# A change to a kernel

A Trainium2 kernel in raw Bass. Each change is traced through the code before it is run; then its result is given, and at the end why.

## The inputs

From the reference program:

~~~python
kernel_name = 'mk_sandwich_d1_jaxref_r8_1c7572'
~~~

The reference program's inputs, by name, type and shape:

~~~text
L0_attn_hidden_states: float32 [2, 1024, 128]
L0_attn_W_basis: float32 [64, 128]
L0_attn_W_v: float32 [128, 128]
L0_attn_b_v: float32 [128]
L0_attn_W_o: float32 [128, 128]
L0_attn_b_o: float32 [128]
L0_ffn_gate_w: float32 [64, 128]
L0_ffn_gate_bias: float32 [64]
L0_ffn_Wg: float32 [64, 88, 128]
L0_ffn_Wu: float32 [64, 88, 128]
L0_ffn_Wd: float32 [64, 128, 88]
L0_ffn_Sg: float32 [176, 128]
L0_ffn_Su: float32 [176, 128]
L0_ffn_Sd: float32 [128, 176]
~~~

## The kernel

This version passes the check below. Parts that the changes do not touch are left out, as marked.

~~~python
from contextlib import ExitStack
import numpy as np
import concourse.bass as bass
from concourse import mybir
F32 = mybir.dt.float32
F32R = mybir.dt.float32r
BF16 = mybir.dt.bfloat16
I32 = mybir.dt.int32
U32 = mybir.dt.uint32
ACT = mybir.ActivationFunctionType
ALU = mybir.AluOpType
AX = mybir.AxisListType
P = 128
# ... lines 14 to 23 left out
def build(nc, x, w_basis_t, w_v, b_v, w_o_t, b_o, gate_w_t, gate_bias, w_experts, w_shared_up,
# ... lines 25 to 28 left out
    QUADS = TILES // 4
    QPB = seq // 512
    TPB = seq // P
    ROUNDS, SETS = w_experts.shape[0], w_experts.shape[1]
    SHARED, _, TWO_S = w_shared_up.shape
    SROWS = TWO_S // 2
# ... lines 35 to 38 left out
    E = EXPERTS
# ... lines 40 to 43 left out
    ST = 4 * len(SPARSE)
    CHOSEN = TOP_GROUPS * GE // 4
    HID = ROUNDS * PACK
    UNIT_TILES = 2
    PAIR_TILES = (ST * P * CHOSEN + E * (P - 1)) // P
    BURST = -(-PAIR_TILES // UNIT_TILES)
    PAIR_TILES = BURST * UNIT_TILES
    BURST_AFTER = 4
    assert CHOSEN == 8 and PAIR_TILES <= P
# ... lines 53 to 56 left out
    pair_x = nc.dram_tensor("pair_x", [PAIR_TILES * P, C], F32, kind="Internal").ap()
    pair_y = nc.dram_tensor("pair_y", [PAIR_TILES * P, C], F32, kind="Internal").ap()
    with ExitStack() as ctx:
# ... lines 60 to 62 left out
        def sb(name, shape, dt=F32):
            return ctx.enter_context(nc.sbuf_tensor(name, shape, dt))
        def sem(name):
            return ctx.enter_context(nc.semaphore(name))
        ps = ctx.enter_context(nc.psum_tensor("ps", [P, 8, 512], F32))
# ... lines 68 to 84 left out
        hid = sb("hid", [P, 4, 512])
# ... lines 86 to 90 left out
        w_raw = sb("w_raw", [P, 2 * SETS, 3 * P])
# ... lines 92 to 154 left out
        sh_raw = sb_early("sh_raw", [P, SHARED, 3 * P])
        sh_hi = sb_early("sh_hi", [P, SHARED, 2 * P], F32R)
        sh_lo = sb_early("sh_lo", [P, SHARED, 2 * P], F32R)
        zero = sb_early("zero", [P, 8 * C])
        marks = sb_early("marks", [P, ST, E], BF16)
        before = sb_early("before", [P, P], BF16)
        ones = sb_early("ones", [P, P], BF16)
        tile_before = sb_early("tile_before", [E, E], BF16)
        through = sb_early("through", [E, E], BF16)
        factor = sb_early("factor", [E, 2], BF16)
        tile_no = sb_early("tile_no", [E, P])
        tile_start = sb_early("tile_start", [E, ST])
        over = sb_early("over", [E, ST])
        tiles_of = sb_early("tiles_of", [E, 1], BF16)
        passed = sb_early("passed", [E, P], BF16)
# ... lines 170 to 175 stand in the diff
        pair_in = sb_during("pair_in", [P, 4, 4, C])
        pair_xt = sb_during("pair_xt", [P, 2, 2 * P])
        pair_g = sb_during("pair_g", [P, 2, UNIT_TILES, HID])
        pair_h = sb_during("pair_h", [P, 2, UNIT_TILES, HID])
        pair_ht = sb_during("pair_ht", [HID, 2, 2 * P])
        pair_out = sb_during("pair_out", [P, 4, UNIT_TILES, C])
        during.close()
        picked = sb("picked", [P, 3, CHOSEN, C])
        total = sb("total", [P, 2, C])
        s_x = [sem(f"x_loaded{q}") for q in range(QUADS)]
        s_x0 = [sem(f"x_tile_loaded{t}") for t in range(4)]
        s_wb = sem("basis_loaded")
        s_wvl = sem("value_weights_loaded")
        s_bol = sem("out_bias_loaded")
        s_gwl = sem("gate_weights_loaded")
# ... lines 191 to 235 left out
        s_rtp = sem("route_t_psum")
        s_rthi = sem("route_t_hi_ready")
        s_rt = sem("route_t_ready")
        s_rwp = sem("route_w_psum")
        s_rw = sem("route_w_ready")
        s_wl = [sem(f"expert_w_loaded{k}") for k in range(2 * SETS)]
        s_shl = sem("shared_w_loaded")
        s_gap = sem("shared_gap_cleared")
        s_shhi = sem("shared_hi_ready")
        s_shlo = sem("shared_lo_ready")
        s_whi = sem("w_hi_ready")
        s_wlo0 = sem("first_w_lo_ready")
        s_wlo = sem("w_lo_ready")
        s_gate = sem("gate_psum")
        s_up = sem("up_psum")
# ... lines 251 to 256 stand in the diff
        s_eps = sem("eps_column_made")
        s_dev = sem("deviation_ready")
        s_yvar = sem("y_variance_ready")
        s_wc = sem("last_down_weights_centered")
        s_y = sem("y_ready")
        s_out = sem("out_stored")
        s_zero = sem("zero_made")
        s_fill = sem("pairs_cleared")
        s_tri = sem("rank_constants_made")
        s_mark = sem("choices_marked")
        s_cnt = sem("counts_psum")
        s_tiles = sem("tiles_counted")
        s_rank = sem("ranks_psum")
        s_slots = sem("slots_ready")
        s_place = sem("places_ready")
# ... lines 272 to 274 left out
        s_tab = sem("unit_table_ready")
# ... lines 276 to 292 left out
        s_half = sem("pairs_halved")
        s_red = sem("pairs_summed")
        s_wgt = sem("pairs_weighed")
        s_pw = sem("pair_weights_ready")
        s_fvar = sem("sparse_variance_ready")
        s_frstd = sem("sparse_rstd_ready")
        s_fy = sem("sparse_y_ready")
        def stage(name):
            if name[0] in "ACNT" and len(name) == 3:
                return name[0], int(name[1]), int(name[2])
            return name[0], int(name[1:]), 0
        def stages(names):
            return [stage(name) for name in names.split()]
        PE_ORDER = stages(
            "P0 Q0 K0 A00 V0 P1 A01 A02 T00 Q1 A03 T02 C00 C01 T04 T06 A10 C02 C03 A11 P2 T10 "
            "V1 A12 A13 T11 Q2 T12 T13 C10 C11 P3 T14 A20 V2 Q3 T15 T16 A21 T17 C12 C13 T20 "
# ... lines 309 to 315 stand in the diff
            "T12 T13 Q2 C11 P3 A13 T14 T15 Q3 T16 T17 Y0 A20 A21 C13 R1 E0 T20 A22 R2 F0 A23 "
            "L0 L1 T22 T24 A30 T26 C21 A31 T30 C23 T31 Y1 T32 T33 A32 E1 T34 F1 T35 A33 C31 Z0 "
            "T36 T37 Y2 C33 Z1 E2 F2 Y3 O0 Z2 E3 F3 Z3 R3 G2 Z4 O1 Z5 Z6 N20 N21 Z7 Z8 G3 Z9 "
            "Z10 N30 N31 Z11 Z12 Z13 R4 Z14 R5 Z15 R6 "
        )
        DVE_ORDER = stages(
            "S0 P0 S1 B0 B1 Q0 K0 A00 V0 A01 A02 S2 A03 Q1 A10 S3 A11 A12 V1 A13 U0 Q2 A20 X0 "
            "V2 A21 Q3 A22 A23 U1 V3 X1 A30 F0 A31 H0 A32 J0 I0 L0 O0 U2 M0 A33 X2 F1 H1 J1 Z0 "
            "I1 L1 O1 Z1 U3 X3 M1 F2 H2 Y0 Z2 J2 F3 I2 O2 M2 Y1 Z3 G2 H3 J3 Z4 Y2 Z5 I3 O3 "
            "M3 Y3 Z6 Z7 Z8 G3 Z9 Z10 Z11 Z12 Z13 R4 Z14 R5 Z15 R6 "
        )
        POOL_ORDER = stages(
            "B0 S1 P1 S2 P2 S3 D0 K0 P3 X0 R0 D1 R1 R2 F0 X1 L0 L1 E0 J0 D2 M0 F1 X2 J1 E1 D3 "
            "X3 F2 M1 E2 J2 R3 F3 M2 E3 I0 J3 I1 M3 "
            + " ".join(f"I{n}" for n in range(2, 32))
        )
# ... lines 332 to 341 left out
        def rows_before(q, r):
            mine = rows_bank(q, r)
            own = range(mine, mine + 1 + q % QPB)
            found = [k for k, (p, n) in enumerate(ROWS[:4 * q + r])
                     if rows_bank(p, n) in own or rows_bank(p, n) + p % QPB in own]
# ... lines 347 to 354 left out
        def turn_bank(q, n):
            return 6 if TURNS.index((q, n)) % 2 == 0 else 0
# ... lines 357 to 363 left out
        FIRST = [(q, c, False) for q in range(QUADS) for c in range(SHARED)]
        FIRST += [(q, c, True) for q in DENSE for c in range(SETS)]
        FIRST_STEPS = len(FIRST)
        SHARED_STEPS = QUADS * SHARED
        def weighted(s):
            if s >= FIRST_STEPS:
                return s - (SHARED_STEPS - 1)
            return sum(routed for _, _, routed in FIRST[:s + 1])
        def ups_through(s):
            if s >= FIRST_STEPS:
                return s + 1 - QUADS
            return sum(not is_rest(k) for k in range(s + 1))
        def is_rest(s):
            return s < FIRST_STEPS and FIRST[s][1:] == (1, False)
        def is_routed(s):
            return s >= FIRST_STEPS or FIRST[s][2]
        STEPS0 = SHARED_STEPS
# ... lines 381 to 386 stand in the diff
        WIDE_LAG = 3
        LAST_S = ALL_STEPS - PER_ROUND
        def up_banks(s):
            if WIDE_FROM <= s < LAST_S:
                return ((4, 5), (2, 3), (1, 6))[(s - WIDE_FROM) % 3]
            return ((4, 5), (2, 3))[s % 2]
        def last_in_banks(s):
            return next((t for t in range(s - 1, -1, -1) if up_banks(t) == up_banks(s)), None)
        LAST = [(q, c, 0, 512 if q == DENSE[0] else 256)
                for pair in ((0, 1), (2, 3)) for q in DENSE for c in pair]
        LAST += [(DENSE[1], c, 256, 256) for c in range(SETS)]
        UNITS = [(q, 0, 4) for q in DENSE[:-1]] + [(DENSE[-1], lo, 2) for lo in (0, 2)]
        def unit_step(u):
            return (5, 7, 11)[u]
        def unit_bank(u):
            return (1, 0, 7)[u]
        PE_TAIL = stages(
            "Z0 D0 Z1 D1 Z2 D2 Z3 D3 Z4 D4 Z5 D5 Z6 D6 Z7 D7 Z8 T0 D8 Z9 D9 Z10 D10 Z11 D11 T1 "
            "D12 T2 D13 "
# ... lines 406 to 413 left out
        def acc_bank(q):
            return (6, 7, 0, 7)[q]
        def pair_bank(u):
            return (1, 6)[u % 2]
        def step_of(r, k):
            return r * PER_ROUND + STEPS0 + k
        def raw_of(r, c):
            return (r * SETS + c) % (2 * SETS)
        def quad_of(k):
            return DENSE[k % 2]
        def last_user(n):
            r, c = n // SETS, n % SETS
            if r == 0:
                return max(s for s in range(FIRST_STEPS) if FIRST[s][1:] == (c, True))
            return step_of(r, 2 * c + 1)
        def later(s, n):
            return s >= n
        def wait_w_lo(engine, n):
            if n < SETS:
                engine.wait_ge(s_wlo0, n + 1)
            else:
                engine.wait_ge(s_wlo, n + 1 - SETS)
        def x_parts(q):
            if q in SPARSE:
                return xs_hi, xs_lo, 512 * q
            return x_hi, x_lo, 512 * dense_at(q)
        ROUND_STEPS = [(r, k) for r in range(1, ROUNDS - 1) for k in range(PER_ROUND)]
        WEIGH_AT = {(BURST_AFTER + 1) * PER_ROUND + 7 + 5 * t: t for t in range(ST - 1)}
        HALVE_AT = {at + 1: t for at, t in WEIGH_AT.items()}
# ... lines 443 to 448 stand in the diff
            for n in range(2):
                sp.dma_start(x_sb[:, n, :], x_tiles[:, n, :]).then_inc(s_x0[n], 16)
            for half in range(2):
                sp.dma_start(wb_sb[:, R * half:R * half + R], w_basis_t).then_inc(s_wb, 16)
            def load_quad(q):
                sp.dma_start(x_sb[:, 4 * q:4 * q + 4, :],
                             x_tiles[:, 4 * q:4 * q + 4, :]).then_inc(s_x[q], 16)
            load_quad(1)
            sp.dma_start(gw_sb[:], gate_w_t).then_inc(s_gwl, 16)
            sp.dma_start(gb_sb[:], gate_bias.to_broadcast([P, E])).then_inc(s_gwl, 16)
            load_quad(2)
            load_quad(3)
            own = P - SROWS
            ups = [w_shared_up[c].rearrange("h (g n) -> h g n", g=2) for c in range(SHARED)]
            full = sh_raw[:, 0, 0:WD].rearrange("p (g n) -> p g n", g=2)
            sp.dma_start(full[:, :, 0:SROWS], ups[0]).then_inc(s_shl, 16)
            sp.dma_start(full[:, :, SROWS:P], ups[1][:, :, 0:own]).then_inc(s_shl, 16)
            sp.dma_start(sh_raw[0:SROWS, 0, WD:WD + P], w_shared_down[0]).then_inc(s_shl, 16)
            sp.dma_start(sh_raw[SROWS:P, 0, WD:WD + P],
                         w_shared_down[1, 0:own]).then_inc(s_shl, 16)
            sp.dma_start(sh_raw[:, 1, 0:REST], ups[1][:, 1, own:SROWS]).then_inc(s_shl, 16)
            sp.dma_start(sh_raw[:, 1, GATE_AT:GATE_AT + REST],
                         ups[1][:, 0, own:SROWS]).then_inc(s_shl, 16)
            sp.dma_start(sh_raw[0:REST, 1, WD:WD + P],
                         w_shared_down[1, own:SROWS]).then_inc(s_shl, 16)
            for n in range(2 * SETS):
                sp.dma_start(w_raw[:, n, :], w_experts[n // SETS, n % SETS]).then_inc(s_wl[n], 16)
            sp.wait_ge(s_zero, 1)
            for n in range(PAIR_TILES // 8):
                sp.dma_start(pair_x[8 * P * n:8 * P * n + 8 * P].rearrange("(p a) c -> p (a c)", a=8),
                             zero[:]).then_inc(s_fill, 16)
            def late_weights():
                for r in range(ROUNDS):
                    for c in range(0, SETS, 2):
                        yield (gu_w[:, r, WD * c:WD * c + 2 * WD].rearrange("p (c n) -> p c n", c=2),
                               w_experts[r, c:c + 2, :, 0:WD].rearrange("c h n -> h c n"))
                for k in range(PACK):
                    for c in range(0, SETS, 2):
                        e = PER_CHUNK * c
                        rows = w_experts[:, c:c + 2, :, WD:WD + P].rearrange(
# ... lines 489 to 505 left out
            def reload(n):
# ... lines 507 to 509 left out
                sp.wait_ge(s_down, last_user(old) + 1)
                sp.dma_start(w_raw[:, n % (2 * SETS), :], w_experts[n // SETS, n % SETS]
                             ).then_inc(s_wl[n % (2 * SETS)], 16)
            BEFORE = (BURST_AFTER + 3) * SETS
            for n in range(2 * SETS, BEFORE):
# ... lines 515 to 521 left out
                if n == 2 * SETS:
                    sp.wait_ge(s_fill, 16 * (PAIR_TILES // 8))
                    sp.wait_ge(s_rw, SETS * len(DENSE))
                    sp.wait_ge(s_tab, 1)
# ... lines 526 to 529 left out
            for u in range(BURST):
                g = (u + 9) // 2
                if u % 2 == 1 and g < PAIR_TILES // 4:
# ... lines 533 to 548 left out
        def _(pool):
# ... lines 550 to 568 left out
            g.tensor_scalar(center[:], ident[:], 1.0 / C, None, ALU.subtract).then_inc(s_center, 1)
# ... lines 570 to 602 left out
            def scatter(n):
                t, half = n // 4, n % 4
                if n == 0:
                    pool.wait_ge(s_fill, 16 * (PAIR_TILES // 8))
# ... lines 607 to 625 left out
            def inv_sqrt_sparse(t):
                pool.wait_ge(s_fvar, t + 1)
                own = slice(t % 2, t % 2 + 1)
                link(g.tensor_scalar(f_var[:, own], f_mv[:, t % 2, 1:2], EPS, None, ALU.add))
                g.tensor_tensor(f_rstd[:, own], f_var[:, own], minus_half[:, 0:1],
                                ALU.pow).then_inc(s_frstd, 1)
            def low_part(q):
# ... lines 633 to 635 left out
                g.tensor_tensor(lo[:, at:at + 512], x2_t[:, :], hi[:, at:at + 512],
                                ALU.subtract).then_inc(s_xlo, 1)
            def inv_sqrt(n, k, shifted=False):
                if n:
                    pool.wait_ge(s_rstd, n)
                if n < len(NORMS):
                    pool.wait_ge(s_var, VARIANCES.index(NORMS[n]) + 1)
# ... lines 643 to 653 left out
            def inv_sqrt_att(q):
                pool.wait_ge(s_rstd, NORMS.index(("D", q)))
# ... lines 656 to 660 left out
            def split_lo(c):
                pool.wait_ge(s_whi, c + 1)
                g.tensor_tensor(w_lo[:, c, :], w_raw[:, c, 0:WD], w_hi[:, c, :],
                                ALU.subtract).then_inc(s_wlo0, 1)
            def norm_x(q):
                n = NORMS.index(("S", q))
# ... lines 667 to 669 left out
                for t in range(4):
                    ins = g.tensor_scalar(xn[:, q % 2, t, :], x_sb[:, 4 * q + t, :],
                                          mv[:, q % 2, t, 0:1], rstd[:, q % 2, t:t + 1],
                                          ALU.subtract, ALU.mult)
# ... lines 674 to 703 left out
            for what, q, _ in POOL_ORDER:
                if what in "SX":
                    inv_sqrt(NORMS.index((what, q)), buffer_of(what, q), what == "X")
# ... lines 707 to 713 left out
                    scatter(q)
                elif what == "P":
                    norm_x(q)
                elif what == "M":
                    write_route(q)
                elif what == "F":
                    add_bias(q)
                elif what == "J":
                    mask_groups(q)
                elif what == "L":
                    pool.wait_ge(s_shhi, q + 1)
                    n = WD if q == 0 else GATE_AT + REST
                    g.tensor_tensor(sh_lo[:, q, 0:n], sh_raw[:, q, 0:n], sh_hi[:, q, 0:n],
                                    ALU.subtract).then_inc(s_shlo, 1)
                elif what == "R":
# ... lines 729 to 734 stand in the diff
                gather(t)
            for t in range(ST - 2, ST):
                inv_sqrt_sparse(t)
            for what, k, _ in POOL_TAIL:
                if what == "Y":
                    inv_sqrt(len(NORMS) + k, 2 + k % 2)
        @block.scalar
        def _(act):
            a = nc.scalar
            def keep_xn_t(q):
                act.wait_ge(s_xn_tp, q + 1)
                if q >= 2:
                    act.wait_ge(s_lat, q - 1)
                    act.wait_ge(s_vp, q - 1)
                a.copy(xn_t[:, q % 2, :], ps[:, 0, :]).then_inc(s_xn_t, 1)
            def keep_latent(q):
                own = slice(512 * q, 512 * q + 512)
                act.wait_ge(s_lat, q + 1)
                a.copy(lat_hi[:, own], ps[:, 1, :]).then_inc(s_lhi, 1)
                act.wait_ge(s_lhi, q + 1)
                a.activation(lat_hl[0:R, own], lat_hi[0:R, own], ACT.Identity,
# ... lines 756 to 762 left out
            def norm_x1(q):
                if q >= 1:
                    act.wait_ge(s_x2p, q)
                scale(NORMS.index(("X", q)), 2 + q % 2, lambda t: x1_sb[:, 4 * q + t, :],
                      lambda t: normed(q, t)).then_inc(s_xn2, 1)
            def keep_att(q, h):
# ... lines 769 to 776 left out
                a.copy(att[:, q % 2, 2 * h:2 * h + 2, :], bank[:, :, 0:C]).then_inc(s_att, 1)
# ... lines 778 to 787 left out
            def keep_turn(q, n):
                act.wait_ge(s_etp, TURNS.index((q, n)) + 1)
# ... lines 790 to 792 left out
                a.copy(dst, src).then_inc(s_eta, 1)
            def expert_input(q):
# ... lines 795 to 798 left out
                a.copy(x2_t[:, :], ps[:, 0, :]).then_inc(s_x2, 1)
                hi, _, at = x_parts(q)
                a.copy(hi[:, at:at + 512], ps[:, 0, :]).then_inc(s_xhi, 1)
# ... lines 802 to 807 left out
            def route_hi(q):
                act.wait_ge(s_rtp, dense_at(q) + 1)
                if dense_at(q) >= 1:
                    act.wait_ge(s_rwp, SETS * dense_at(q))
                a.copy(route_t[:], ps[:, 1, :]).then_inc(s_rthi, 1)
            def keep_route(q, h):
                for g in (2 * h, 2 * h + 1):
                    at = 512 * dense_at(q)
                    n = SETS * dense_at(q) + g
                    act.wait_ge(s_rwp, n + 1)
                    a.copy(route_w[:, g, at:at + 512],
                           ps[:, 2 + n % 2, :]).then_inc(s_rw, 1)
            def split_hi(n):
                c = n % SETS
                load = n % (2 * SETS)
                act.wait_ge(s_wl[load], 16 * (n // (2 * SETS) + 1))
# ... lines 824 to 829 stand in the diff
                if is_routed(s):
                    a.activation(bank, bank, ACT.Silu).then_inc(s_gated, 1)
                    return
                if later(s, 2):
                    act.wait_ge(s_hid, s - 1)
                if is_rest(s):
                    a.activation(gated[0:REST, k % 2, :], ps[GATE_AT:GATE_AT + REST, up_banks(s)[0], :],
                                 ACT.Silu).then_inc(s_gated, 1)
                else:
                    a.activation(gated[:, k % 2, :], bank, ACT.Silu).then_inc(s_gated, 1)
            def keep_pair_x(u):
                act.wait_ge(s_pxp, u + 1)
                if u >= 2:
                    act.wait_ge(s_pgu, u - 1)
                a.copy(pair_xt[:, u % 2, :], ps[:, 4, 0:2 * P]
                       ).then_inc(s_px, 1)
# ... lines 846 to 851 left out
            def keep_pair_y(u):
# ... lines 853 to 855 left out
                a.copy(pair_out[:, u % 4].rearrange("p t c -> p (t c)"),
# ... lines 857 to 869 left out
            for what, q, n in ACT_ORDER:
# ... lines 871 to 874 left out
                elif what == "K":
                    act.wait_ge(s_wvop, 1)
                    a.copy(wvo_sb[:], ps[:, 7, 0:C]).then_inc(s_wvo, 1)
# ... lines 878 to 893 left out
                elif what == "L":
# ... lines 895 to 897 left out
                    n = WD if q == 0 else GATE_AT + REST
                    a.copy(sh_hi[:, q, 0:n], sh_raw[:, q, 0:n]).then_inc(s_shhi, 1)
# ... lines 900 to 903 left out
                elif what == "O":
                    act.wait_ge(s_down, SHARED * q + SHARED)
                    a.copy(y_t[:, q, :], ps[:, acc_bank(q), :]).then_inc(s_ysh, 1)
# ... lines 907 to 912 left out
                    ins = a.activation(picked[:, b, k, :], picked[:, b, k, :], ACT.Copy,
                                       scale=pair_w[:, t, k:k + 1])
                ins.then_inc(s_wgt, 1)
            def turned_shared(q):
                act.wait_ge(s_yshp, q + 1)
                a.copy(shared_y[:, 4 * q:4 * q + 4, :].rearrange("p t c -> p (t c)"),
                       ps[:, 6, :]).then_inc(s_ysht, 1)
            def burst():
                keep_pair_x(0)
                keep_pair_x(1)
                for i in range(-1, BURST + 1):
                    if 2 <= i + 2 < BURST:
                        keep_pair_x(i + 2)
                    if i + 1 < BURST:
                        pair_gate(i + 1)
                    if i >= 1:
# ... lines 929 to 934 stand in the diff
                    split_hi(r * SETS + 3 + k // 2)
                if (r, k) == (BURST_AFTER, PER_ROUND - 1):
                    burst()
                at = r * PER_ROUND + k
                if at in WEIGH_AT:
                    weigh_pairs(WEIGH_AT[at])
            for what, k, _ in ACT_TAIL:
                if what == "Z":
                    gate(k, LAST_S + k, w=LAST[k][3])
                elif what == "R":
                    split_hi((ROUNDS - 1) * SETS + k)
                elif what == "K":
                    weigh_pairs(k)
                elif what == "P":
                    act.wait_ge(s_eps, 1)
                    a.activation(deviation[:, 0, 2:3], eps_col[:], ACT.Sqrt)
# ... lines 951 to 960 left out
                elif what == "O":
                    act.wait_ge(s_down, LAST_S + unit_step(k) + 1)
                    a.copy(y_t[:, k, :], ps[:, acc_bank(DENSE[k]), :]).then_inc(s_yt, 1)
        @block.vector
        def _(dve):
# ... lines 966 to 986 left out
            def latent_lo(q):
                own = slice(512 * q, 512 * q + 512)
                dve.wait_ge(s_lhi, q + 1)
                link(v.tensor_tensor(lat_lo[:, own], ps[:, 1, :], lat_hi[:, own], ALU.subtract))
                v.tensor_scalar(lat_hl[R:2 * R, own], lat_lo[R:2 * R, own], SCALE, None,
# ... lines 992 to 1000 left out
            def norm_x0():
# ... lines 1002 to 1004 left out
                for t in range(4):
                    ins = v.tensor_scalar(xn[:, 0, t, :], x_sb[:, t, :], mv[:, 0, t, 0:1],
                                          rstd[:, 0, t:t + 1], ALU.subtract, ALU.mult)
                    ins.then_inc(s_xn0, 1)
            def add_attention(q):
                k = 2 + q % 2
                dve.wait_ge(s_rstd, NORMS.index(("D", q)) + 1)
# ... lines 1012 to 1017 left out
            tt = v.tensor_tensor
            def route_lo(q):
                dve.wait_ge(s_rthi, dense_at(q) + 1)
                low = route_t[E:P, :]
                tt(low, ps[E:P, 1, :], low, ALU.subtract).then_inc(s_rt, 1)
            def sigmoid_of_tanh(q):
                dve.wait_ge(s_sc, q + 1)
                own = scores[:, q % 2]
                v.tensor_scalar(own, own, 0.5, 0.5, ALU.mult, ALU.add).then_inc(s_sig, 1)
            def score_groups(q):
# ... lines 1028 to 1032 left out
                tt(high[:], grp[:, :, 0:4], grp[:, :, 4:8], ALU.max)
                link(tt(low[:], grp[:, :, 0:4], grp[:, :, 4:8], ALU.min))
                tt(pair_sum[:, :, 0:4], high[:], low[:], ALU.add)
                tt(pair_sum[:, :, 4:7], high[:, :, 0:3], high[:, :, 1:4], ALU.add)
                tt(pair_sum[:, :, 7:9], high[:, :, 0:2], high[:, :, 2:4], ALU.add)
                link(tt(pair_sum[:, :, 9:10], high[:, :, 0:1], high[:, :, 3:4], ALU.add))
                link(v.tensor_reduce(group_score[:, :, :].rearrange("p t g -> p (t g)"),
                                     pair_sum[:], AX.X, ALU.max))
            def choose_groups(q):
# ... lines 1042 to 1051 left out
                tt(group_in[:], group_left[:], group_score[:], ALU.not_equal).then_inc(s_gin, 1)
# ... lines 1053 to 1069 left out
            def center_rows(n):
# ... lines 1071 to 1074 left out
                v.tensor_scalar(rows[:], rows[:], wo_mean[:, n, 0:1], None,
                                ALU.subtract).then_inc((s_woc, s_boc)[n], 1)
# ... lines 1077 to 1083 left out
            def weigh(k, s, q, group, lo=0, w=512):
                dve.wait_ge(s_up, ups_through(s))
                if later(s, 2):
                    dve.wait_ge(s_hid, s - 1)
# ... lines 1088 to 1090 left out
            def hidden(k, s, w=512):
                dve.wait_ge(s_upw, weighted(s))
                dve.wait_ge(s_gated, s + 1)
                if later(s, DEEP):
                    dve.wait_ge(s_down, s - (DEEP - 1))
                v.tensor_tensor(hid[:, s % DEEP, 0:w], ps[:, up_banks(s)[0], 0:w], up_w[:, k % 2, 0:w],
                                ALU.mult).then_inc(s_hid, 1)
# ... lines 1098 to 1120 left out
            def keep_units():
                dve.wait_ge(s_unit, 1)
                gate, down = [ps[0:1, 6, P * i:P * i + PAIR_TILES].rearrange("p (u t) -> p u t", t=UNIT_TILES)
# ... lines 1124 to 1127 left out
                v.tensor_copy(unit_at[:, 2:, 1, :], down).then_inc(s_tab, 1)
            def pair_weights(i):
                t = i // 3
                if i == 0:
                    dve.wait_ge(s_route, len(SPARSE))
                if i % 3 == 0:
                    link(tt(found[:], place[:, t, :].unsqueeze(1).to_broadcast([P, CHOSEN, E]),
                            chosen[:, t, :].unsqueeze(2).to_broadcast([P, CHOSEN, E]), ALU.is_equal))
                elif i % 3 == 1:
                    link(tt(found[:], found[:],
                            weights[:, t, :].unsqueeze(1).to_broadcast([P, CHOSEN, E]), ALU.mult))
                else:
                    link(v.tensor_reduce(pair_w[:, t, :], found[:], AX.X, ALU.add))
                if i + 1 == 3 * ST:
                    v.tensor_scalar(pair_w[:], pair_w[:], ROUTED_SCALE, None,
                                    ALU.mult).then_inc(s_pw, 1)
            def split_lo(n):
                c = n % SETS
                dve.wait_ge(s_whi, n + 1)
# ... lines 1147 to 1152 stand in the diff
                    dve.wait_ge(s_php, u - 1)
                bank = ps[:, 2 + u % 2, :].rearrange("p (t n) -> p t n", t=UNIT_TILES)
                tt(pair_h[:, u % 2], bank[:, :, HID:2 * HID], pair_g[:, u % 2],
                   ALU.mult).then_inc(s_ph, 1)
            def keep_pair_h(u):
                dve.wait_ge(s_php, u + 1)
                if u >= 2:
                    dve.wait_ge(s_pdn, u - 1)
                v.tensor_copy(pair_ht[:, u % 2, :],
                              ps[0:HID, 5, 0:2 * P]).then_inc(s_pht, 1)
            def burst():
                pair_hidden(0)
                for i in range(BURST):
                    keep_pair_h(i)
                    if i + 1 < BURST:
                        pair_hidden(i + 1)
                    if i % 2 == 1 and 3 <= i < 3 + 6 * ST:
                        pair_weights(i // 2 - 1)
            def halve(t):
                b = t % 3
                dve.wait_ge(s_wgt, t + 1)
                tt(picked[:, b, 0:4], picked[:, b, 0:4], picked[:, b, 4:8],
                   ALU.add).then_inc(s_half, 1)
            def sum_pairs(t):
                b, own = t % 3, t % 2
# ... lines 1178 to 1180 left out
                link(tt(picked[:, b, 0:2], picked[:, b, 0:2], picked[:, b, 2:4], ALU.add))
                tt(total[:, own, :], picked[:, b, 0], picked[:, b, 1], ALU.add).then_inc(s_red, 1)
            def moments(t):
                own = t % 2
# ... lines 1185 to 1187 left out
                link(tt(total[:, own, :], total[:, own, :], shared_y[:, t, :], ALU.add))
                link(v.bn_stats(f_stats[:, own, :], total[:, own, :]))
                v.bn_aggr(f_mv[:, own, :], f_stats[:, own, :]).then_inc(s_fvar, 1)
            def finish(t):
                own = t % 2
                dve.wait_ge(s_frstd, t + 1)
                link(v.tensor_scalar(total[:, own, :], total[:, own, :], f_mv[:, own, 0:1],
                                     f_rstd[:, own:own + 1], ALU.subtract, ALU.mult))
                tt(x_sb[:, t, :], total[:, own, :], x1_sb[:, t, :], ALU.add).then_inc(s_fy, 1)
            for what, q, n in DVE_ORDER:
# ... lines 1198 to 1210 left out
                elif what == "K":
                    dve.wait_ge(s_wvop, 2)
                    dve.wait_ge(s_boc, 1)
                    tt(bo_sb[:], bo_sb[:], ps[:, 6, 0:C], ALU.add).then_inc(s_bias, 1)
# ... lines 1215 to 1246 left out
                elif what == "Z":
                    rows = REST if is_rest(q) else P
                    bank = up_banks(q)[0 if is_rest(q) else 1]
                    dve.wait_ge(s_gated, q + 1)
                    dve.wait_ge(s_up, ups_through(q))
                    if q >= DEEP:
                        dve.wait_ge(s_down, q - (DEEP - 1))
                    tt(hid[0:rows, q % DEEP, :], gated[0:rows, q % 2, :], ps[0:rows, bank, :],
                       ALU.mult).then_inc(s_hid, 1)
                elif what == "L":
                    mark(q)
                elif what == "Y":
                    (count_tiles, give_slots, find_passed, keep_units)[q]()
                elif what == "R":
                    split_lo(q)
            for r, k in ROUND_STEPS:
# ... lines 1263 to 1268 stand in the diff
                    burst()
                at = r * PER_ROUND + k
                if at in HALVE_AT:
                    halve(HALVE_AT[at])
                if at in SUM_AT:
                    sum_pairs(SUM_AT[at])
                if at in MOMENTS_AT:
                    moments(MOMENTS_AT[at])
                if at in FINISH_AT:
                    finish(FINISH_AT[at])
            for what, k, _ in DVE_TAIL:
                if what == "Z":
                    q, c, lo, w = LAST[k]
                    weigh(k, LAST_S + k, q, c, lo, w)
                    hidden(k, LAST_S + k, w)
# ... lines 1284 to 1293 left out
                elif what == "C":
                    load = (ROUNDS * SETS - 1) % (2 * SETS)
                    dve.wait_ge(s_wl[load], 16 * len(range(load, ROUNDS * SETS, 2 * SETS)))
                    rows = w_raw[:, load, WD:WD + P]
                    link(v.bn_stats(wc_stats[:], rows))
                    link(v.bn_aggr(wc_mean[:], wc_stats[:]))
                    v.tensor_scalar(wc[:], rows, wc_mean[:, 0:1], None,
                                    ALU.subtract).then_inc(s_wc, 1)
                elif what == "O":
                    dve.wait_ge(s_down, LAST_S + unit_step(k))
                    dve.wait_ge(s_yt, k)
                    rest = y_t[:, dense_at(DENSE[1]), 256:512]
                    tt(rest, ps[:, 6, 0:256], rest, ALU.add).then_inc(s_yt, 1)
# ... lines 1307 to 1329 left out
        def _(pe):
# ... lines 1331 to 1346 left out
            def wait_turn(q, n):
                pe.wait_ge(s_eta, TURNS.index((q, n)) + 1)
# ... lines 1349 to 1371 left out
            def banks23_free(at):
                st = banks23_user(at)
                if st and st[0] == "Z":
                    pe.wait_ge(s_hid, st[1] + 1)
# ... lines 1376 to 1394 left out
            def score_rows(q, r, at):
# ... lines 1396 to 1405 left out
                own = lat_hl[:, 512 * q + P * r:512 * q + P * r + P]
                for lo in range(0, P * i + P, 512):
# ... lines 1408 to 1410 left out
                    t_.matmul(o[:, 0:w], own, lat_hi[:, keys], start=True, stop=False)
                    mm = t_.matmul(o[:, 0:w], own, lat_lo[:, keys], start=False, stop=True)
# ... lines 1413 to 1415 left out
            def turn_exp(q, n, at):
                k = 4 * q + n // 2
                m = TURNS.index((q, n))
# ... lines 1419 to 1478 left out
            def products(out_, hi, lo, mhi, mlo, start, stop):
                t_.matmul(out_, hi, mhi, start=start, stop=False)
                t_.matmul(out_, hi, mlo, start=False, stop=False)
                return t_.matmul(out_, lo, mhi, start=False, stop=stop)
            def gate_up(k, s, q, whi, wlo, lo=0, w=512):
# ... lines 1484 to 1486 left out
                if last_in_banks(s) is not None:
                    pe.wait_ge(s_hid, last_in_banks(s) + 1)
                if s == WIDE_FROM + 2:
                    pe.wait_ge(s_po, BURST)
                products(ps[:, gate_at, 0:w], whi[:, 0:P], wlo[:, 0:P], mhi[:, cols],
                         mlo[:, cols], True, True).then_inc(s_gate, 1)
                products(ps[:, up_at, 0:w], whi[:, P:WD], wlo[:, P:WD],
                         mhi[:, cols], mlo[:, cols], True, True).then_inc(s_up, 1)
            def rest_gate_up(s, q):
# ... lines 1496 to 1498 left out
                if later(s, 2):
                    pe.wait_ge(s_hid, s - 1)
                products(ps[0:n, up_banks(s)[0], :], sh_hi[:, 1, 0:n], sh_lo[:, 1, 0:n],
                         mhi[:, cols], mlo[:, cols], True, True).then_inc(s_gate, 1)
            def down(s, q, weights_, n, start=False, stop=False, lo=0, w=512):
                pe.wait_ge(s_hid, s + 1)
                t_.matmul(ps[:, acc_bank(q) if lo == 0 else 6, 0:w], weights_[0:n, WD:WD + P],
                          hid[0:n, s % DEEP, 0:w], start=start, stop=stop).then_inc(s_down, 1)
            def last_down(s):
                pe.wait_ge(s_wc, 1)
                pe.wait_ge(s_hid, s + 1)
                for t in range(2):
                    own = slice(P * t, P * t + P)
                    mm = t_.matmul(ps[:, unit_bank(len(UNITS) - 1), own], hid[:, s % DEEP, own], wc[:],
# ... lines 1513 to 1533 left out
            def first_down(s):
# ... lines 1535 to 1546 left out
                raw = w_raw[:, c, :] if routed else sh_raw[:, c, :]
# ... lines 1548 to 1578 left out
            def turn_shared(q):
                if q == 0:
                    pe.wait_ge(s_tab, 1)
# ... lines 1582 to 1643 left out
            def pair_gate_up(u, at):
# ... lines 1645 to 1647 left out
                for t in range(UNIT_TILES):
                    first = nc.s_assert_within(
                        at[t], min_val=0, max_val=WD * (SETS - 1) + PACK * (PER_CHUNK - 1),
                        skip_runtime_bounds_check_because="63 rows of 0 or 1, times 8 or 136")
                    own = gu_w[:, :, bass.ds(first, WD)].rearrange("p r (h n) -> p h r n", h=2)
                    mm = t_.matmul(ps[:, 2 + u % 2, 256 * t:256 * t + 2 * HID],
                                   pair_xt[:, u % 2, P * t:P * t + P],
                                   own[:, :, :, 0:PACK],
# ... lines 1656 to 1658 left out
                pe.wait_ge(s_ph, u + 1)
                if u >= 1:
                    pe.wait_ge(s_pht, u)
                for t in range(UNIT_TILES):
                    mm = t_.transpose(ps[0:HID, 5, P * t:P * t + P],
                                      pair_h[:, u % 2, t, :], ident[:])
                mm.then_inc(s_php, 1)
            def pair_down(u, at):
                pe.wait_ge(s_pht, u + 1)
                if u < 2:
                    pe.wait_ge(s_ysht, len(SPARSE))
                else:
                    pe.wait_ge(s_po, u - 1)
                rows = down_w[:, :, :].rearrange("k e h -> k (e h)")
                for t in range(UNIT_TILES):
                    mm = t_.matmul(ps[:, pair_bank(u), P * t:P * t + P],
# ... lines 1675 to 1683 stand in the diff
            def burst(lagged):
                pe.wait_ge(s_hid, lagged[0] + 1)
                turn_pairs(0)
                turn_pairs(1)
                for s in lagged:
                    dense_down(s)
                for b in range(3):
                    pe.wait_ge(s_late[b], 16 * len(range(b, 2 * ROUNDS + 2 * PACK, 3)))
                pe.wait_ge(s_tab, 1)
                pair_gate_up(0, unit_offsets(0)[0])
                for i in range(BURST + 1):
                    gate_at, down_at = unit_offsets(i + 1)
                    if i + 2 < BURST:
                        turn_pairs(i + 2)
                    if i + 1 < BURST:
                        pair_gate_up(i + 1, gate_at)
                    if i < BURST:
                        turn_pair_hidden(i)
                    if i >= 1:
                        pair_down(i - 1, down_at)
                pe.wait_ge(s_px, BURST)
                pe.wait_ge(s_pht, BURST)
# ... lines 1706 to 1712 stand in the diff
                gate_up(k, s, quad_of(k), w_hi[:, c, :], w_lo[:, c, :])
                if not after:
                    dense_down(s - lag)
# ... lines 1716 to 1722 stand in the diff
                    q, c, lo, w = LAST[k]
                    if q == DENSE[0]:
                        wait_w_lo(pe, (ROUNDS - 1) * SETS + c)
                    gate_up(k, LAST_S + k, q, w_hi[:, c, :], w_lo[:, c, :], lo, w)
                elif what == "D":
                    kd = k - LAG
                    if kd == len(LAST) - 1:
                        last_down(LAST_S + kd)
                    elif kd < 0:
                        dense_down(LAST_S + kd)
                    else:
                        q, c, lo, w = LAST[kd]
                        if lo and c == 0:
                            pe.wait_ge(s_po, BURST)
                        down(LAST_S + kd, q, w_raw[:, raw_of(ROUNDS - 1, c), :], P, start=(lo > 0 and c == 0),
# ... lines 1738 to 1750 left out
def kernel(L0_attn_hidden_states, L0_attn_W_basis, L0_attn_W_v, L0_attn_b_v, L0_attn_W_o,
# ... lines 1752 to 1755 left out
    E, I, H = L0_ffn_Wg.shape
# ... lines 1757 to 1784 left out
~~~

## The check

Each version is built for the chip and then run in the instruction-level simulator with its race detector on. The run must end, and the outputs must be finite and agree with the reference within bounds. A version can fail by a data race, a semaphore race, a deadlock, NaN or inf, wrong values, a read of memory that it has not written, or a refusal by the build. The simulator fills memory that was never written with NaN and refuses most reads of bytes that still belong to an earlier tile.

## Change 1, to the kernel above

~~~diff
--- before.py
+++ after.py
@@ -170,6 +170,10 @@
         early.close()
         gu_w = sb("gu_w", [P, ROUNDS, SETS * 2 * P + P])
         down_w = sb("down_w", [HID, E, C])
+        hid_hi = sb("hid_hi", [P, 2, 512], F32R)
+        hid_lo = sb("hid_lo", [P, 2, 512], F32R)
+        down_hi = sb("down_hi", [P, 4, P], F32R)
+        down_lo = sb("down_lo", [P, 4, P], F32R)
         during = ExitStack()
         def sb_during(name, shape):
             return during.enter_context(nc.sbuf_tensor(name, shape, F32))
@@ -251,6 +255,10 @@
         s_gated = sem("gated_ready")
         s_upw = sem("up_weighted")
         s_hid = sem("hidden_ready")
+        s_hhi = sem("hidden_hi_ready")
+        s_hlo = [sem(f"hidden_lo_ready{b}") for b in range(2)]
+        s_dhi = sem("down_hi_ready")
+        s_dlo = sem("down_lo_ready")
         s_down = sem("down_done")
         s_yt = sem("y_t_ready")
         s_yp = sem("y_psum")
@@ -309,7 +317,7 @@
             "A22 A23 E0 V3 F0 T22 A30 C20 T24 A31 T26 C21 T30 A32 T31 C22 C23 T32 T33 C30 A33 "
             "E1 T34 F1 T35 C31 T36 Z0 T37 C32 C33 Z1 D0 E2 F2 D1 Z2 X0 E3 F3 Z3 X1 D2 G2 Z4 X2 D3 "
             "Z5 D4 Z6 N20 X3 D5 N21 Z7 Z8 D6 G3 Z9 D7 Z10 D8 N30 D9 N31 Z11 Z12 D10 Z13 D11 "
-            "Z14 D12 Z15 D13 "
+            "Z14 D12 Z15 "
         )
         ACT_ORDER = stages(
             "P0 Q0 K0 A00 P1 A01 T00 Q1 T02 A02 A03 C01 T04 T06 A10 R0 C03 A11 T10 P2 T11 A12 "
@@ -381,6 +389,7 @@
         PER_ROUND = len(DENSE) * SETS
         ALL_STEPS = STEPS0 + ROUNDS * PER_ROUND
         LAG = 2
+        EARLY_LAG = 3
         DEEP = 4
         WD = 2 * P
         WIDE_FROM = (BURST_AFTER + 1) * PER_ROUND + STEPS0
@@ -443,6 +452,23 @@
         SUM_AT = {at + 2: t for at, t in WEIGH_AT.items()}
         MOMENTS_AT = {at + 3: t for at, t in WEIGH_AT.items()}
         FINISH_AT = {at + 5: t for at, t in WEIGH_AT.items()}
+        LOW_BY = {(r, c): "DVE" for r in (1, 2, 3) for c in (1, 3)} | {(4, c): "POOL" for c in range(SETS - 1)}
+        SPLIT_SETS = sorted(LOW_BY)
+        SPLIT_STEPS = [(r, 2 * c + h) for r, c in SPLIT_SETS for h in range(2)]
+        def split_at(r, k):
+            return SPLIT_STEPS.index((r, k)) if (r, k) in SPLIT_STEPS else None
+        def split_set(n):
+            own = (n // SETS, n % SETS)
+            return SPLIT_SETS.index(own) if own in LOW_BY else None
+        def split_step(s):
+            return split_at((s - STEPS0) // PER_ROUND, (s - STEPS0) % PER_ROUND)
+        def low_makers(i):
+            r, k = SPLIT_STEPS[i]
+            return LOW_BY[r, k // 2]
+        def lower_behind(engine, r, k):
+            s = step_of(r, k) - 1
+            i = split_step(s) if s >= FIRST_STEPS else None
+            return i if i is not None and low_makers(i) == engine else None
         block = ctx.enter_context(nc.Block())
         @block.sync
         def _(sp):
@@ -729,6 +755,16 @@
                     split_lo(q)
                 elif what == "E":
                     low_part(q)
+            def hidden_lo(i):
+                s = step_of(*SPLIT_STEPS[i])
+                pool.wait_ge(s_hhi, i + 1)
+                if i >= 2:
+                    pool.wait_ge(s_down, step_of(*SPLIT_STEPS[i - 2]) + 1)
+                g.tensor_tensor(hid_lo[:, i % 2, :], hid[:, s % DEEP, :], hid_hi[:, i % 2, :],
+                                ALU.subtract).then_inc(s_hlo[i % 2], 1)
+            for i in range(len(SPLIT_STEPS)):
+                if low_makers(i) == "POOL":
+                    hidden_lo(i)
             for b in range(4):
                 pool.wait_ge(s_ps[b], 16 * (BURST // 4))
             for t in range(ST):
@@ -824,6 +860,23 @@
                 if n >= SETS:
                     act.wait_ge(s_up, ups_through(last_user(n - SETS)))
                 a.copy(w_hi[:, c, :], w_raw[:, load, 0:WD]).then_inc(s_whi, 1)
+                j = split_set(n)
+                if j is not None:
+                    if j == 0:
+                        act.wait_ge(s_tab, 1)
+                        act.wait_ge(s_fill, 16 * (PAIR_TILES // 8))
+                        act.wait_ge(s_down, SHARED_STEPS)
+                    else:
+                        act.wait_ge(s_dhi, j)
+                    if j >= 4:
+                        act.wait_ge(s_down, step_of(SPLIT_SETS[j - 4][0], 2 * SPLIT_SETS[j - 4][1] + 1) + 1)
+                    a.copy(down_hi[:, j % 4, :], w_raw[:, load, WD:WD + P]).then_inc(s_dhi, 1)
+            def hidden_hi(i):
+                s = step_of(*SPLIT_STEPS[i])
+                act.wait_ge(s_hid, s + 1)
+                if i >= 2:
+                    act.wait_ge(s_down, step_of(*SPLIT_STEPS[i - 2]) + 1)
+                a.copy(hid_hi[:, i % 2, :], hid[:, s % DEEP, :]).then_inc(s_hhi, 1)
             def gate(k, s, w=512):
                 act.wait_ge(s_gate, s + 1)
                 bank = ps[:, up_banks(s)[0], 0:w]
@@ -929,6 +982,8 @@
                         keep_pair_y(i - 1)
             for r, k in ROUND_STEPS:
                 gate(k, step_of(r, k))
+                if step_of(r, k) > FIRST_STEPS and split_step(step_of(r, k) - 1) is not None:
+                    hidden_hi(split_step(step_of(r, k) - 1))
                 if (r, k) in ((1, 0), (1, 4)):
                     turned_shared(k // 4)
                 if k % 2 == 1:
@@ -1147,6 +1202,20 @@
                 dve.wait_ge(s_up, ups_through(last_user(n - SETS)))
                 tt(w_lo[:, c, :], w_raw[:, n % (2 * SETS), 0:WD], w_hi[:, c, :],
                    ALU.subtract).then_inc(s_wlo, 1)
+                j = split_set(n)
+                if j is not None:
+                    dve.wait_ge(s_dhi, j + 1)
+                    if j >= 4:
+                        dve.wait_ge(s_down, step_of(SPLIT_SETS[j - 4][0], 2 * SPLIT_SETS[j - 4][1] + 1) + 1)
+                    tt(down_lo[:, j % 4, :], w_raw[:, n % (2 * SETS), WD:WD + P], down_hi[:, j % 4, :],
+                       ALU.subtract).then_inc(s_dlo, 1)
+            def hidden_lo(i):
+                s = step_of(*SPLIT_STEPS[i])
+                dve.wait_ge(s_hhi, i + 1)
+                if i >= 2:
+                    dve.wait_ge(s_down, step_of(*SPLIT_STEPS[i - 2]) + 1)
+                tt(hid_lo[:, i % 2, :], hid[:, s % DEEP, :], hid_hi[:, i % 2, :],
+                   ALU.subtract).then_inc(s_hlo[i % 2], 1)
             def pair_hidden(u):
                 dve.wait_ge(s_pg, u + 1)
                 if u >= 2:
@@ -1263,6 +1332,8 @@
                 s = step_of(r, k)
                 weigh(k, s, quad_of(k), k // 2)
                 hidden(k, s)
+                if lower_behind("DVE", r, k) is not None:
+                    hidden_lo(lower_behind("DVE", r, k))
                 if k % 2 == 1:
                     split_lo(r * SETS + 3 + k // 2)
                 if (r, k) == (BURST_AFTER, PER_ROUND - 1):
@@ -1675,9 +1746,19 @@
                                    pair_ht[:, u % 2, P * t:P * t + P], rows[:, bass.ds(at[t], C)],
                                    start=True, stop=True)
                 mm.then_inc(s_pdn, 1)
+            def split_down(s, i):
+                j = split_set(s_set(s))
+                pe.wait_ge(s_dlo, j + 1)
+                pe.wait_ge(s_hlo[i % 2], i // 2 + 1)
+                products(ps[:, acc_bank(quad_of(s % PER_ROUND)), :], down_hi[:, j % 4, :], down_lo[:, j % 4, :],
+                         hid_hi[:, i % 2, :], hid_lo[:, i % 2, :], False, False).then_inc(s_down, 1)
+            def s_set(s):
+                return (s - STEPS0) // PER_ROUND * SETS + (s - STEPS0) % PER_ROUND // 2
             def dense_down(s):
                 if s < FIRST_STEPS:
                     first_down(s)
+                elif split_step(s) is not None:
+                    split_down(s, split_step(s))
                 else:
                     k = (s - STEPS0) % PER_ROUND
                     down(s, quad_of(k), w_raw[:, raw_of((s - STEPS0) // PER_ROUND, k // 2), :], P)
@@ -1706,7 +1787,7 @@
             for r, k in ROUND_STEPS:
                 s = step_of(r, k)
                 c = k // 2
-                lag = LAG if r <= BURST_AFTER else WIDE_LAG
+                lag = EARLY_LAG if r <= BURST_AFTER else WIDE_LAG
                 after = r == BURST_AFTER + 1 and k < lag
                 if k % 2 == 0:
                     wait_w_lo(pe, r * SETS + c)
@@ -1716,7 +1797,7 @@
                 if (r, k) in ((1, 1), (1, 5)):
                     turn_shared(k // 4)
                 if (r, k) == (BURST_AFTER, PER_ROUND - 1):
-                    burst([s - LAG + 1 + n for n in range(LAG)])
+                    burst([s - EARLY_LAG + 1 + n for n in range(EARLY_LAG)])
             dense_down(LAST_S - WIDE_LAG)
             for what, k, _ in PE_TAIL:
                 if what == "Z":
~~~

### Trace

1. Hunks, in order.
 - Adds SBUF `hid_hi`, `hid_lo` (4 KiB per partition each) and `down_hi`, `down_lo` (2 KiB each), placed before the `during` buffers.
 - Adds semaphores `s_hhi`, `s_hlo[2]`, `s_dhi`, `s_dlo`.
 - Drops `D13` from `PE_ORDER`.
 - Adds `EARLY_LAG = 3`.
 - Adds the tables `LOW_BY`, `SPLIT_SETS` and `SPLIT_STEPS`.
 - Pool gets `hidden_lo` for round 4.
 - ACT `split_hi` also makes `down_hi`; `hidden_hi` is new.
 - DVE `split_lo` also makes `down_lo`; DVE `hidden_lo` is new.
 - PE gets `split_down`. The lag through round 4 goes from 2 to 3, and `burst` receives three lagged steps.

2. Numbers. `LAST` and the offset bound (8 or 136) give SETS = 4. Two dense quads give PER_ROUND = 8, and SHARED_STEPS = STEPS0 = 8. FIRST_STEPS = 16, `step_of(1,0)` = 16 and WIDE_FROM = 48. SPLIT_SETS is (1,1),(1,3),(2,1),(2,3),(3,1),(3,3),(4,0),(4,1),(4,2), so there are 18 split steps: i=0 is step 18, i=1 is 19, i=2 is 22, i=12 is 40, i=17 is 45.

3. Does dropping `D13` lose or repeat a down? The order now ends D12, Z15. Round step 16 issues `dense_down(13)`, and so on to step 47, which issues 44. The burst gets `[45, 46, 47]`. In round 5, k < 3 is `after`, and step 51 issues 48. Every down is issued once, and `s_down` keeps its count.

4. Does lag 3 starve the four `hid` slots? `hidden(s)` waits for `s_down >= s-3`, the down of s-4. PE issues that before `gate_up(s)`. At s=16 it needs 13 downs, D0 to D12. No cycle arises.

5. Are the split operands ready and protected? ACT `hidden_hi(0)` runs in iteration 19 after `wait_ge(s_hid, 19)`, and DVE `hidden_lo(0)` follows on `s_hhi >= 1`. PE issues down(18) after `gate_up(21)`, waiting for `s_hlo[0] >= 1` and `s_dlo >= 1`. Middle trip i=12: Pool waits for `s_hhi >= 13` and the down of i=10 (step 38), and PE waits for `s_hlo[0] >= 7`. Last, i=17: PE waits for `s_hlo[1] >= 9`. DVE and Pool both increment `s_hlo`, but Pool's i=12 follows down(38), which itself waited for `s_hlo[0] >= 6`. Pool's i=13 follows down(39) in the same way. The increments are ordered.

6. Can a `hid` slot be rewritten while ACT, DVE or Pool copies it? `hidden(s+4)` needs down(s) complete, and down(s) waits for `s_hlo`, which follows `s_hhi`. That chain closes it. For `hid_hi` and `hid_lo`, slot i%2 waits for the down of i-2.

7. `down_hi` slots: j=4 comes at n=13 in iteration 29 and waits for down(19). j=8 comes at n=18 in iteration 39 and waits for down(35), which PE issues after `gate_up(38)`. Neither is circular. `w_raw` reloads wait for the set's last down, which follows `s_dlo`. The first `down_hi` write, n=5, waits for `s_tab`, `s_fill` and eight downs before using space that `early` may have held. The full `early` list is left out, so the overlap cannot be totalled. Neither can the 12 KiB of growth.

8. Are the operands legal and exact enough? Both matmul operands are F32R in all three products, as in `gate_up`. The destination is the accumulator bank with start False, and only the last product increments `s_down`. Pool reads only SBUF, so its lack of a PSUM port does not matter. The accumulator index `s % PER_ROUND` equals k because STEPS0 is 8.

9. What does the longer lag do to the burst's opening wait? PE runs
 `pe.wait_ge(s_hid, lagged[0] + 1)` and then `turn_pairs(0)`.
 With the old lag at s=47, `lagged` was [46, 47] and the wait was `s_hid >= 47`, so `hidden(46)` was done. Now `lagged` is [45, 46, 47] and the wait is `s_hid >= 46`, which covers only `hidden(45)`.

10. Which bank does `turn_pairs` write? `keep_pair_x` reads `ps[:, 4, 0:2 * P]` for every u after `s_pxp`, so the turned pairs land in bank 4. `up_banks(46)` takes the `s % 2 == 0` case below WIDE_FROM: (4, 5). Bank 4 thus holds step 46's gate. ACT runs Silu there in place, and DVE `hidden(46)` reads `ps[:, up_banks(s)[0], 0:w]`.

11. Does another wait cover `hidden(46)` before `turn_pairs(0)`?
 - `gate_up(47)` uses banks (2,3); `last_in_banks(47)` is 45, so its wait is again `s_hid >= 46`.
 - down(44) is i=16 and waits for `s_hlo[0] >= 9`. Pool reached that from `s_hhi >= 17`, which ACT raises in iteration 45, after `gate(45)` and before `gate(46)`.
 - The dense downs 45, 46 and 47, whose waits would cover it, are issued after both `turn_pairs` calls.
 - The body of `turn_pairs` is left out. Its source is `pair_in`, filled from scattered rows; the printed producers of those rows do not depend on step 46. The old expression protected exactly this bank.

12. Consequence: TensorE may write bank 4 while ACT or DVE still uses step 46's gate. PE order does not help, since the readers are on other engines. The Trainium skill's page on PSUM says two engines on one bank and quadrant at once are not arbitrated: the chip raises a collision, and semaphores must guard the bank. Even without overlap in time, an early transpose would overwrite the gate before it is multiplied.

13. Banks 2 and 3 of step 47: before `pair_gate_up(0)`, down(47) waits for `s_hid >= 48`, so bank 2 is safe there. Bank 5 of step 46 is covered by that same wait before `turn_pair_hidden(0)`. Only bank 4 is exposed.

14. Weighing: the split chain, its counts and its slot reuse close. No printed line produces a deadlock. The exposed place is the burst's first wait, weakened by one step through `lagged[0]`. The missing order exists on every schedule, so the race detector should report PE's bank 4 write against step 46's gate accesses. The remaining doubt is a wait in the unseen body of `turn_pairs`, plus the space total. The forecast is a data race.

Verdict before the run: it fails with a data race (chance of passing: 9 in 100).

### Result

The version failed with a data race.

~~~text
PsumBankConflict: PSUM bank conflict (core 0): PE WRITE(ps) and the earlier Activation WRITE(ps) both use PSUM bank 4, partitions 0-31, and nothing orders them: the earlier instruction is Activation instruction #225 and engine PE is only synchronized with Activation instructions through #223.
Prior Instruction I-1762 : ACT Activation wait:S[gate_psum]>=47 out=[dt.float32@ps_set+2048:[[4096, 128], [1, 512]]] in=[dt.float32@ps_set+2048:[[4096, 128], [1, 512]], 0, 1, 0] func=ActivationFunctionType.Silu  update:S[gated_ready]++1
Current Instruction I-5531 :  PE Matmult wait:S[pair_tiles_loaded0]>=16 out=[dt.float32@ps_set+2048:[[4096, 128], [1, 128]]] in=[dt.float32@ident_set:[[128, 128], [1, 128]], dt.float32@pair_in_set:[[2048, 128], [1, 128]]] start_tensor_calc=True stop_tensor_calc=True is_transpose=True tile_size=(128, 128) tile_position=(0, 0) 
~~~

## Trying a fix

Step 9 already found this, with steps 10 and 11. The message's Activation #225, the Silu waiting for `gate_psum` >= 47, is `gate(46)`; PE's bank 4 transpose knows only #223. The burst's first wait must cover `hidden(46)`, the last step but one in `lagged`.

~~~diff
--- before.py
+++ after.py
@@ -1764,5 +1764,5 @@
                     down(s, quad_of(k), w_raw[:, raw_of((s - STEPS0) // PER_ROUND, k // 2), :], P)
             def burst(lagged):
-                pe.wait_ge(s_hid, lagged[0] + 1)
+                pe.wait_ge(s_hid, lagged[-2] + 1)
                 turn_pairs(0)
                 turn_pairs(1)
~~~

`lagged[-2]` is 46, so PE waits for `s_hid >= 47`; `hidden(46)` follows Silu #225 and is the last reader of bank 4. No cycle arises: `hidden(46)` needs 43 downs and PE has issued down(44) by then. Banks 2 and 5 stay covered by down(47). The failing run reached the transpose, so the earlier split steps look sound. Left-out waits between the reloads and the pair loads remain the main doubt. Chance of passing: 88 in 100.

The patched version passed the check.

The run confirms that waiting for `hidden(46)` removes the conflict, that no deadlock follows and that the check finds no second fault. It does not test the rest of the change hunk by hunk, and the patched version was not run on a chip. The patch cures the fault and keeps the three-step lag. It gives up only the chance for the first transposes to start before `hidden(46)` is done. The doubt about waits near the reloads rested on left-out lines; no deadlock came of it.

## Why change 1 failed

The rule comes from the PSUM page of the Trainium skill: two engines that use one bank and quadrant must be ordered by a semaphore. With the old lag of 2, the first element of `lagged` happened to be the last user of bank 4, and that protected the bank in the passing kernel.

A chip is exposed too (not run): that page says a same-bank collision is not arbitrated and raises an error, and an early transpose would overwrite a gate still in use.

The trace in hindsight. The trace's forecast was right by the real cause. Steps 9 to 11 decided it. One phrase of step 11 is too wide: "The dense downs 45, 46 and 47, whose waits would cover it". Down 45 is split and waits for `s_dlo` and for `s_hlo[1]` at 9. ACT makes `hidden_hi(17)` after `gate(46)`, so that wait follows the Silu, but it does not cover `hidden(46)`. Only downs 46 and 47 wait for `s_hid` at 47 and 48.

Step 10 inferred the bank from `keep_pair_x`, and step 11 left the body of `turn_pairs` open; the message settles both. The version with change 1 was built and run, which closes the space total of step 7. The patched version passed, which closes the overlap with the early buffers for the simulator.

To carry over. When a change lengthens a pipeline lag, re-evaluate every wait written through the first element of the lagged list: work out which step it now covers and which buffer or PSUM bank the next write takes.
